# A change to a kernel

A Trainium2 kernel in raw Bass. Each change is traced through the code before it is run; then its result is given, and at the end why.

## The kernel

This version passes the check below. Parts that the changes do not touch are left out, as marked.

~~~python
from contextlib import ExitStack
import concourse.bass as bass
from concourse import mybir
F32 = mybir.dt.float32
F16 = mybir.dt.float16
BF16 = mybir.dt.bfloat16
U32 = mybir.dt.uint32
I32 = mybir.dt.int32
ALU = mybir.AluOpType
ACT = mybir.ActivationFunctionType
AX_X = mybir.AxisListType.X
P = 128
EPS = 1e-5
SLOPE = 0.1
TILES = 4
GROUP = TILES * P
SLOTS = 2
RING = 4
SPAN = 20
WARM = 12
TABLE_PARTS = 2
WINDOW = 448
PAD_DST = 1 << 14
MAX_COUNT = 256
PARTS = 3
def up(n, m):
    return -(-n // m)
def wait_from(eng, sem, count):
    if not isinstance(count, int) or count > 0:
        eng.wait_ge(sem, count)
def gnn_kernel(nc, n_edges, x_nat, x_t, src_cols, dst_rows, dst_cols, ea_t, W1n, b1n, W2n, b2n, W1e, b1e, W2e, b2e,
               res_w, dp_scale, gamma, beta, W1_t, b1, out):
    N, D = out.shape
    H = W1n.shape[1]
    FE = W1e.shape[0]
    HE = W1e.shape[1]
    BLKS = up(N, P)
    NP = BLKS * P
    GROUPS = src_cols.shape[1] // TILES
    ITERS = GROUPS // SLOTS
    LAST = up(n_edges, P) - (GROUPS - 1) * TILES
    LOOPS = GROUPS // RING - 1
    NWIN = up(N, WINDOW)
    MC = D + 1
    KEYS = BLKS * SPAN
    CB = 4
    CH = up(BLKS, CB)
    CHUNKS = [(CB * c, min(CB, BLKS - CB * c)) for c in range(CH)]
    BATCH = 5
    NBATCH = BLKS // BATCH
    PIECES = [(BATCH * n, BATCH) for n in range(NBATCH - 1)] + [(BLKS - BATCH, BATCH - 1), (BLKS - 1, 1)]
    LO, KEY, REL = range(3)
    assert 0 < LAST <= TILES and NBATCH * BATCH == BLKS and KEYS <= 512 and NWIN * WINDOW <= NP
    with ExitStack() as ctx:
        def sem(name):
            return ctx.enter_context(nc.semaphore(name))
        def alloc(scope):
            return lambda name, shape, dt=F32: scope.enter_context(nc.sbuf_tensor(name, shape, dt))
        xt_table = nc.dram_tensor("xt_table", [NP, D], F32, kind="Internal")
        hw_table = nc.dram_tensor("hw_table", [NP, D], F32, kind="Internal")
        base_dram = nc.dram_tensor("base_dram", [1, GROUPS], F32, kind="Internal")
        span_dram = nc.dram_tensor("span_dram", [1, GROUPS], F32, kind="Internal")
        sb = alloc(ctx)
        w1e_bd = sb("w1e_bd", [P, 2, P])
        w2e_bd = sb("w2e_bd", [P, P])
        b2e_rows = sb("b2e_rows", [PARTS, TILES, D], BF16)
        ones_row = sb("ones_row", [PARTS, P], BF16)
        ones_col = sb("ones_col", [P, 1])
        b1e_sb = sb("b1e_sb", [P, 1])
        b1e_up = sb("b1e_up", [P, 1])
        b1e_lo = sb("b1e_lo", [P, 1])
        b2n_bc = sb("b2n_bc", [P, D])
        gam_bc = sb("gam_bc", [P, D])
        bet_bc = sb("bet_bc", [P, D])
        b1_bc = sb("b1_bc", [P, D])
        rw_bc = sb("rw_bc", [P, 2])
        scl = sb("scl", [P, 1])
        wab = sb("wab", [D, 2, D])
        ident = sb("ident", [P, P])
        eps_sb = sb("eps_sb", [P, 1])
        iota_k = sb("iota_k", [P, 512], F16)
        iota_s = sb("iota_s", [P, SPAN])
        flags = sb("flags", [P, 2], I32)
        zero_col = sb("zero_col", [P, 1])
        unused = sb("unused", [P, 1])
        aggT = sb("aggT", [MC, NP])
        early = ExitStack()
        eb = alloc(early)
        xT = eb("xT", [D, NP])
        hidT = eb("hidT", [H, NP])
        xt_sb = eb("xt_sb", [P, BLKS, D])
        rows_i = eb("rows_i", [ITERS, SLOTS, GROUP], I32)
        rows_f = eb("rows_f", [ITERS, SLOTS, GROUP])
        w1n_sb = eb("w1n_sb", [D, H])
        w2n_sb = eb("w2n_sb", [H, D])
        b1n_sb = eb("b1n_sb", [H, 1])
        b1n_lo = eb("b1n_lo", [H, 1])
        dst_i = eb("dst_i", [P, GROUPS * TILES], I32)
        low = eb("low", [ITERS, SLOTS])
        high = eb("high", [ITERS, SLOTS])
        base_bc = eb("base_bc", [P, GROUPS])
        span_bc = eb("span_bc", [P, GROUPS])
# ... lines 103 to 120 left out
        A = sb("A", [P, BLKS, NP], BF16)
        EARLY_BLKS = 9
        MLP_BLKS = 2 * NP * 4 // (NP * 2)
        ROW_BLKS = (2 * NP * 4 + BLKS * D * 4 + 2 * SLOTS * GROUP * 4) // (NP * 2)
        assert 4 * (2 * NP + BLKS * D + 2 * SLOTS * GROUP + 3 * GROUPS * TILES + 2 * GROUPS + H + D + 10 * D + 16) <= EARLY_BLKS * NP * 2
        loop = ExitStack()
        lb = alloc(loop)
# ... lines 128 to 140 left out
        tb = alloc(ctx)
        x_sb = tb("x_sb", [P, BLKS, D])
        x1_sb = tb("x1_sb", [P, BLKS, D])
        parts = tb("parts", [P, BLKS, PARTS, D], BF16)
        sq = tb("sq", [P, 2, BATCH, D])
        res = tb("res", [P, BATCH, D])
        x1T = tb("x1T", [D, BATCH, P])
        stat = tb("stat", [P, 2, 4, BATCH])
        rdeg = tb("rdeg", [P, BLKS])
        heavy = tb("heavy", [P, BLKS])
        n_heavy = tb("n_heavy", [1, 1])
        X_FIRST = BATCH * (GROUPS * TILES // (BATCH * D))
        ps = ctx.enter_context(nc.psum_tensor("ps", [P, 8, 512], F32))
# ... lines 154 to 159 left out
        EARLY_PAIRS = 4
        NEAR_BANKS = (0, 1, 6, 7, 2, 3, 4, 5)
        zeroed = sem("zeroed")
        consts = sem("consts")
        first_loaded = sem("first_loaded")
        second_loaded = sem("second_loaded")
        rest_loaded = sem("rest_loaded")
        src_loaded = sem("src_loaded")
# ... lines 168 to 174 left out
        node_act = sem("node_act")
        node_mm = sem("node_mm")
        node_sum = sem("node_sum")
        table_written = sem("table_written")
        span_found = sem("span_found")
        span_written = sem("span_written")
        span_back = sem("span_back")
# ... lines 182 to 234 left out
        part_mid = sem("part_mid")
        parts_ready = sem("parts_ready")
        heavy_found = sem("heavy_found")
        heavy_counted = sem("heavy_counted")
        near_done = sem("near_done")
        near_used = sem("near_used")
        out_ready = sem("out_ready")
        out_written = sem("out_written")
        block = ctx.enter_context(nc.Block())
        def row(ap, nb=BATCH):
            return ap.rearrange("p (a d) -> p a d", a=1).to_broadcast([P, nb, D])
        def a_words(b0, b1):
            return A[:, b0:b1, :].rearrange("p b n -> p (b n)").bitcast(U32)
        CONSTS = 16 * 9
        REST = 16 * 7
        def steps(eng, step):
            for g in range(RING):
                step(g, g, 0)
            with eng.Fori(1, LOOPS) as i:
                for j in range(RING):
                    step(RING * i + j, j, i)
            for g in range(RING * LOOPS, GROUPS):
                step(g, g % RING, g // RING)
        def exists(g):
            return not isinstance(g, int) or g < GROUPS
        def tiles_of(g):
            return LAST if isinstance(g, int) and g == GROUPS - 1 else TILES
        def row_of(v, n):
            return v.rearrange("(a d) -> a d", a=1).to_broadcast([P, n])
        def natural(table):
            return table[:, :].rearrange("(b p) d -> p b d", p=P)
        def lin_of():
            return ps[:, 4:6, :].rearrange("p a n -> p (a n)")[:, 0:BATCH * 2 * D].rearrange("p (b h d) -> p b h d", h=2, d=D)
        def x1t_of():
            return ps[0:D, 2:4, :].rearrange("p a n -> p (a n)")[:, 0:BATCH * P].rearrange("p (b n) -> p b n", n=P)
        def near_of(b):
            half = (b % 2) * 256
            return ps[:, NEAR_BANKS[b // 2 % len(NEAR_BANKS)], half:half + PARTS * D]
        def blocks_of(pair):
            return range(2 * pair, min(2 * pair + 2, BLKS))
        def x1_of(n):
            return x1_sb[:, n * BATCH:(n + 1) * BATCH, :] if 0 <= n < NBATCH else None
        def back_of(n):
            return ps_t[n % 2][:, 0:BATCH * MC].rearrange("p (b c) -> p b c", c=MC)
        @block.sync
        def _(sp):
            cut = (CH + 1) // 2 * CB * P
            sp.dma_start(w1n_sb[:, :], W1n).then_inc(first_loaded, 16)
            sp.dma_start(b1n_sb[:, :], b1n.rearrange("(h a) -> h a", a=1)).then_inc(first_loaded, 16)
            sp.dma_start(xT[:, 0:cut], x_t[:, 0:cut]).then_inc(first_loaded, 16)
            sp.dma_start(w2n_sb[:, :], W2n).then_inc(second_loaded, 16)
            sp.dma_start(b2n_bc[:, :], row_of(b2n, D)).then_inc(second_loaded, 16)
            sp.dma_start(xT[:, cut:NP], x_t[:, cut:NP]).then_inc(second_loaded, 16)
            sp.dma_start(src_sb[:, :], src_cols).then_inc(src_loaded, 16)
            sp.dma_start(dst_i[:, :], dst_cols).then_inc(dst_loaded, 16)
            sp.wait_ge(zeroed, 1)
            for q in range(4):
                sp.dma_start(w1e_bd[q * FE:(q + 1) * FE, q // 2, (q % 2) * HE:(q % 2 + 1) * HE], W1e).then_inc(consts, 16)
            for q in range(2):
                sp.dma_start(w2e_bd[q * HE:(q + 1) * HE, q * D:(q + 1) * D], W2e).then_inc(consts, 16)
                sp.dma_start(b1e_sb[q * HE:(q + 1) * HE, :], b1e.rearrange("(h a) -> h a", a=1)).then_inc(consts, 16)
            sp.dma_start(b2e_sb[:, :, :], b2e.rearrange("(a k d) -> a k d", a=1, k=1).to_broadcast([PARTS, TILES, D])).then_inc(consts, 16)
            for j in range(RING):
                sp.dma_start(ea[:, j, :], ea_t[:, j * P:(j + 1) * P]).then_inc(ea_landed[j], 16)
            sp.wait_ge(span_found, 2)
            sp.dma_start(base_dram[:, :].rearrange("a (i j) -> (a i) j", j=SLOTS), low[:, :]).then_inc(span_written, 16)
            sp.dma_start(span_dram[:, :].rearrange("a (i j) -> (a i) j", j=SLOTS), high[:, :]).then_inc(span_written, 16)
            sp.wait_ge(span_written, 32)
            sp.dma_start(base_bc[:, :], base_dram[:, :].to_broadcast([P, GROUPS])).then_inc(span_back, 16)
            sp.dma_start(span_bc[:, :], span_dram[:, :].to_broadcast([P, GROUPS])).then_inc(span_back, 16)
            sp.dma_start(gam_bc[:, :], row_of(gamma, D)).then_inc(rest_loaded, 16)
            sp.dma_start(bet_bc[:, :], row_of(beta, D)).then_inc(rest_loaded, 16)
            sp.dma_start(b1_bc[:, :], row_of(b1, D)).then_inc(rest_loaded, 16)
            sp.dma_start(rw_bc[:, 0:1], row_of(res_w, 1)).then_inc(rest_loaded, 16)
            sp.dma_start(rw_bc[:, 1:2], row_of(dp_scale, 1)).then_inc(rest_loaded, 16)
            for half in range(2):
                sp.dma_start(wab[:, half, :], W1_t[half * D:(half + 1) * D, :]).then_inc(rest_loaded, 16)
            def load_ahead(g, j, turn):
                if exists(g + RING):
                    sp.wait_ge(h_done, g + 1)
                    sp.dma_start(ea[:, j, :], ea_t[:, bass.ds((g + RING) * P, P)]).then_inc(ea_landed[j], 16)
            steps(sp, load_ahead)
            sp.wait_ge(idx_ready, GROUPS)
            sp.dma_start(x_sb[:, 0:X_FIRST, :], x_nat[0:X_FIRST * P, :].rearrange("(b p) d -> p b d", p=P)).then_inc(x_first_back, 16)
            sp.wait_ge(sums_done, 1)
            sp.dma_start(x_sb[:, X_FIRST:BLKS, :], x_nat[X_FIRST * P:NP, :].rearrange("(b p) d -> p b d", p=P)).then_inc(x_back, 16)
            for n, (b0, nb) in enumerate(PIECES):
                sp.wait_ge(out_ready, n + 1)
                whole = min(nb, N // P - b0)
                if whole:
                    sp.dma_start(out[b0 * P:(b0 + whole) * P, :].rearrange("(b p) d -> p b d", p=P),
                                 x_sb[:, b0:b0 + whole, :]).then_inc(out_written, 16)
                if whole < nb:
                    full = (b0 + whole) * P
                    sp.dma_start(out[full:N, :], x_sb[0:N - full, b0 + whole, :]).then_inc(out_written, 16)
            sp.wait_ge(out_written, 16 * len(PIECES))
        def gather_group(table, index, rows, landed, g, j):
            for k in range(tiles_of(g)):
                nc.gpsimd.indirect_dma_start(
                    out=rows[:, j, k, :], out_offset=None, in_=table[:, :],
                    in_offset=bass.IndirectOffsetOnAxis(ap=index[:, j, k:k + 1], axis=0)).then_inc(landed[j], 16)
        @block.gpsimd
        def _(pool):
            links = [0]
            def pool_link(ins):
                links[0] += 1
                ins.then_inc(pool_chain, 1)
                pool.wait_ge(pool_chain, links[0])
            nc.gpsimd.iota(iota_k[:, :], pattern=[[1, 512]], base=0, channel_multiplier=0,
                           allow_small_or_imprecise_dtypes=True).then_inc(iotas, 1)
            nc.gpsimd.iota(iota_s[:, :], pattern=[[1, SPAN]], base=0, channel_multiplier=0,
                           allow_small_or_imprecise_dtypes=True).then_inc(iotas, 1)
            nc.gpsimd.memset(ident[:, :], 0.0).then_inc(idents, 1)
            pool.wait_ge(idents, 1)
            nc.gpsimd.affine_select(out=ident[:, :], in_=ident[:, :], compare_op=ALU.not_equal, fill=1.0,
                                    base=0, pattern=[[-1, P]], channel_multiplier=1).then_inc(idents, 1)
            nc.gpsimd.memset(a_words(EARLY_BLKS, BLKS), 0).then_inc(a_zero, 1)
            pool.wait_ge(table_written, 16 * TABLE_PARTS)
            def gather(g, j, turn):
                pool.wait_ge(idx_ready, g + 1)
                wait_from(pool, msgs_done, g - RING + 1)
                pool.sem_inc(slot_turns, 1)
                gather_group(xt_table, idx, xg, gathered, g, j)
            steps(pool, gather)
            pool.wait_ge(rest_loaded, REST)
            for n in range(NBATCH + 2):
                if n < NBATCH:
                    y = x1_of(n)
                    pool.wait_ge(normed, n + 1)
                    pool_link(nc.gpsimd.tensor_tensor(y, y, row(gam_bc[:, :]), ALU.mult))
                    pool_link(nc.gpsimd.tensor_tensor(y, y, row(bet_bc[:, :]), ALU.add))
                    nc.gpsimd.tensor_tensor(y, y, x_sb[:, n * BATCH:(n + 1) * BATCH, :], ALU.add).then_inc(rows_mixed, 1)
                if n >= 2:
                    y = x1_of(n - 2)
                    pool.wait_ge(root_added, n - 1)
                    nc.gpsimd.tensor_tensor(y, y, row(b1_bc[:, :]), ALU.add).then_inc(bias_added, 1)
            pool.wait_ge(flag_made, 2)
            fast = nc.gpsimd.value_load(flags[0:1, 1:2], min_val=0, max_val=1)
            with pool.If(fast == 0):
                pool.wait_ge(g_table_written, 16)
                def g_gather(g, j, turn):
                    pool.wait_ge(g_idx_ready, g + 1)
                    wait_from(pool, g_msgs, g - RING + 1)
                    pool.sem_inc(slot_turns, 1)
                    gather_group(hw_table, g_idx, g_xg, g_gathered, g, j)
                steps(pool, g_gather)
        @block.scalar
        def _(act):
# ... lines 383 to 386 left out
            for c, (b0, nb) in enumerate(CHUNKS):
                act.wait_ge(node_h, c + 1)
                nc.scalar.activation(hidT[:, b0 * P:(b0 + nb) * P], ps[:, c, 0:nb * P], ACT.Identity, bias=b1n_lo[:, 0:1],
                                     scale=SLOPE).then_inc(node_lo, 1)
            for t in range(TABLE_PARTS):
                c0, c1 = CH * t // TABLE_PARTS, CH * (t + 1) // TABLE_PARTS
                b0, b1 = CHUNKS[c0][0], sum(CHUNKS[c1 - 1])
                act.wait_ge(node_sum, c1)
# ... lines 395 to 397 left out
            def copy_idx(g, j, turn):
                wait_from(act, gathered[j], 16 * TILES * turn)
                nc.scalar.copy(idx[:, j, :], src_sb[:, bass.ds(g * TILES, TILES)]).then_inc(idx_ready, 1)
            def copy_keys(g, s):
                wait_from(act, oh_done, g - 1)
                nc.scalar.copy(keyf[:, s, :], keys[:, bass.ds(g * 3 * TILES, 3 * TILES)]).then_inc(keyf_ready, 1)
            def g_copy_key(layer, g, s):
                wait_from(act, g_rel_done[layer], NWIN * (g - 1))
                nc.scalar.copy(g_key[:, s, :], g_dst[:, bass.ds(g * TILES, TILES)]).then_inc(g_key_ready[layer], 1)
            def g_load(layer):
                act.dma_start(g_src[:, :], src_cols).then_inc(g_loaded[layer], 16)
                act.dma_start(g_dst_i[:, :], dst_cols).then_inc(g_loaded[layer], 16)
            def leaky(g, s):
                act.wait_ge(h_done, g + 1)
                wait_from(act, et_done, g - 1)
                z = ps_h[s].rearrange("p (a e) -> p a e", a=2)
                nc.scalar.activation(hT[:, s, 0, :, :], z, ACT.Relu, bias=b1e_up[:, 0:1], scale=1.0 - SLOPE)
                nc.scalar.activation(hT[:, s, 1, :, :], z, ACT.Identity, bias=b1e_lo[:, 0:1],
                                     scale=SLOPE).then_inc(leaky_done, 1)
            for j in range(RING):
                copy_idx(j, j, 0)
            act.wait_ge(node_mm, CH)
            act.wait_ge(node_act, CH)
            w = a_words(0, MLP_BLKS)
            nc.scalar.activation(w.bitcast(F32), zero_col[:, 0:1].to_broadcast([P, w.shape[1]]), ACT.Copy).then_inc(a_zero, 1)
            act.wait_ge(flag_made, 1)
            fast0 = nc.scalar.value_load(flags[0:1, 0:1], min_val=0, max_val=1)
            with act.If(fast0 == 1):
                for g in range(SLOTS):
                    copy_keys(g, g)
                    leaky(g, g)
                act.wait_ge(table_written, 16 * TABLE_PARTS)
                act.wait_ge(span_found, 2)
                w = a_words(MLP_BLKS, ROW_BLKS)
                nc.scalar.activation(w.bitcast(F32), zero_col[:, 0:1].to_broadcast([P, w.shape[1]]), ACT.Copy).then_inc(a_zero, 1)
                def ahead(g, j, turn):
                    if exists(g + RING):
                        copy_idx(g + RING, j, turn + 1)
                    if exists(g + SLOTS):
                        copy_keys(g + SLOTS, j % SLOTS)
                        leaky(g + SLOTS, j % SLOTS)
# ... lines 439 to 443 left out
                def g_ahead(g, j, turn):
                    g_copy_key(0, g, j % SLOTS)
                    leaky(g, j % SLOTS)
                    if exists(g + RING):
                        copy_idx(g + RING, j, turn + 1)
                steps(act, g_ahead)
            def squares(count, which, y, nb=BATCH):
                act.wait_ge(summed, count)
                nc.scalar.activation(sq[:, which, 0:nb, :], y, ACT.Square).then_inc(squared, 1)
            def roots(count, which, nb=BATCH):
                act.wait_ge(stat_ready, count)
                nc.scalar.activation(stat[:, which, 2, 0:nb], stat[:, which, 1, 0:nb], ACT.Sqrt, bias=eps_sb[:, 0:1],
                                     scale=1.0 / D).then_inc(root, 1)
            def x1_transposed(n):
                act.wait_ge(x1t_done, n + 1)
                wait_from(act, lin_done, n)
                nc.scalar.copy(x1T[:, :, :], x1t_of()).then_inc(x1t_copied, 1)
            def part_one(n):
                act.wait_ge(lin_done, n + 1)
                nc.scalar.copy(parts[:, n * BATCH:(n + 1) * BATCH, 0, :], lin_of()[:, :, 1, :]).then_inc(part_hi, 1)
            def part_two(n):
                act.wait_ge(part_res, n + 1)
                nc.scalar.copy(parts[:, n * BATCH:(n + 1) * BATCH, 1, :], res[:, :, :]).then_inc(part_mid, 1)
            nc.scalar.activation(unused[:, :], eps_sb[:, :], ACT.Sqrt)
            for n in range(NBATCH + 2):
                first, second, last = n < NBATCH, 1 <= n <= NBATCH, n >= 2
                count = (n if n < 1 else 2 * n - 1)
                rows, before = x1_of(n), x1_of(n - 1)
                if first:
                    squares(count + 1, 0, rows)
                if second:
                    squares(count + first + 1, 1, before)
                if first:
                    roots(count + 1, 0)
                if last:
                    part_one(n - 2)
                if second:
                    roots(count + first + 1, 1)
                if last:
                    part_two(n - 2)
                if second:
                    x1_transposed(n - 1)
            act.wait_ge(flag_made, 2)
            fast1 = nc.scalar.value_load(flags[0:1, 1:2], min_val=0, max_val=1)
            with act.If(fast1 == 0):
                g_load(1)
                act.wait_ge(g_table, 1)
                act.dma_start(natural(hw_table), x_sb[:, :, :]).then_inc(g_table_written, 16)
                act.wait_ge(g_ready[1], 1)
                def g_copies(g, j, turn):
                    wait_from(act, g_gathered[j], 16 * TILES * turn)
                    nc.scalar.copy(g_idx[:, j, :], g_src[:, bass.ds(g * TILES, TILES)]).then_inc(g_idx_ready, 1)
                    g_copy_key(1, g, j % SLOTS)
                steps(act, g_copies)
            for n, (b0, nb) in enumerate(PIECES):
                squares(2 * NBATCH + n + 1, 0, x_sb[:, b0:b0 + nb, :], nb)
                roots(2 * NBATCH + n + 1, 0, nb)
        @block.tensor
        def _(pe):
            pe.wait_ge(zeroed, 1)
            ones = msg[:, :, :, :].rearrange("p s k c -> p (s k c)")
            for _ in range(WARM):
                nc.tensor.matmul(ps[:, 7, 0:2 * P], ones[:, 0:P], ones[:, 0:2 * P], start=True, stop=True)
            def node_hidden(c):
                b0, nb = CHUNKS[c]
                nc.tensor.matmul(ps[:, c, 0:nb * P], w1n_sb[:, :], xT[:, b0 * P:(b0 + nb) * P], start=True,
                                 stop=True).then_inc(node_h, 1)
            def node_rows(c):
                b0, nb = CHUNKS[c]
                pe.wait_ge(node_act, c + 1)
                for t in range(nb):
                    mm = nc.tensor.matmul(ps[:, c, t * D:(t + 1) * D], hidT[:, (b0 + t) * P:(b0 + t + 1) * P], w2n_sb[:, :],
                                          start=True, stop=True)
                mm.then_inc(node_mm, 1)
            pe.wait_ge(first_loaded, 16 * 3)
            for c in range(CH):
                if c == (CH + 1) // 2:
                    pe.wait_ge(second_loaded, 16 * 3)
                node_hidden(c)
                if c == (CH + 1) // 2:
                    for before in range(c - 1):
                        node_rows(before)
                if c > (CH + 1) // 2:
                    node_rows(c - 2)
            node_rows(CH - 2)
            node_rows(CH - 1)
            pe.wait_ge(node_sum, CH)
            pe.wait_ge(consts, CONSTS)
            pe.wait_ge(zeroed, 1)
            pe.wait_ge(bias_ready, 4)
            def hidden(g, j, turn):
                sl = j % SLOTS
                pe.wait_ge(ea_landed[j], 16 * (turn + 1))
                wait_from(pe, leaky_done, g - 1)
                for a in range(2):
                    mm = nc.tensor.matmul(ps_h[sl][:, a * P:(a + 1) * P], w1e_bd[:, a, :], ea[:, j, :], start=True, stop=True)
                mm.then_inc(h_done, 1)
            def edge_rows(g, sl):
                wait_from(pe, msgs_done, g - 1)
                nc.tensor.matmul(ps_e[sl], ones_row[:, :], b2e_rows[:, :, :].rearrange("a k d -> a (k d)"), start=True, stop=False)
                pe.wait_ge(leaky_done, g + 1)
                for a in range(2):
                    for part in range(2):
                        mm = nc.tensor.matmul(ps_e[sl][:, a * P:(a + 1) * P], hT[:, sl, part, a, :], w2e_bd[:, :],
                                              start=False, stop=(a == 1 and part == 1))
                mm.then_inc(et_done, 1)
            def adjacency(g, sl):
                pe.wait_ge(oh_done, g + 1)
                wait_from(pe, a_added, g - 1)
                for k in range(TILES):
                    mm = nc.tensor.matmul(ps_a[sl], oh_lo[:, sl, k, :], oh_key[:, sl, k, :], start=(k == 0), stop=(k == TILES - 1))
                mm.then_inc(a_done, 1)
            def sums(g, sl):
                pe.wait_ge(msgs_done, g + 1)
                wait_from(pe, s_added, g - 1)
                for k in range(TILES):
                    mm = nc.tensor.matmul(ps_s[sl], msg[:, sl, k, :], oh_rel[:, sl, k, :], start=(k == 0), stop=(k == TILES - 1))
                mm.then_inc(s_done, 1)
            def g_windows(layer, rows, ready, g, sl):
                pe.wait_ge(ready, g + 1)
                for w in range(NWIN):
                    n = NWIN * g + w
                    b = (NWIN * sl + w) % 2
                    pe.wait_ge(g_oh_done[layer], n + 1)
                    wait_from(pe, g_added[layer], n - 1)
                    for k in range(TILES):
                        mm = nc.tensor.matmul(ps_w[b], rows[:, sl, k, :], g_oh[:, b, k, :], start=(k == 0), stop=(k == TILES - 1))
                    mm.then_inc(g_win_done[layer], 1)
            pe.wait_ge(flag_made, 1)
            fast0 = nc.tensor.value_load(flags[0:1, 0:1], min_val=0, max_val=1)
            with pe.If(fast0 == 1):
                hidden(0, 0, 0)
                hidden(1, 1, 0)
                adjacency(0, 0)
                edge_rows(0, 0)
                def step(g, j, turn):
                    sl, nx = j % SLOTS, (j + 1) % SLOTS
                    if exists(g + 1):
                        edge_rows(g + 1, nx)
                    sums(g, sl)
                    if exists(g + 1):
                        adjacency(g + 1, nx)
                    if exists(g + 2):
                        hidden(g + 2, (j + 2) % RING, turn + (j + 2) // RING)
                steps(pe, step)
            with pe.Else():
                def g_step(g, j, turn):
                    hidden(g, j, turn)
                    edge_rows(g, j % SLOTS)
                    g_windows(0, msg, msgs_done, g, j % SLOTS)
                steps(pe, g_step)
            def back(n, done, used):
                if n >= 2:
                    pe.wait_ge(used, n - 1)
                for t in range(BATCH):
                    b = n * BATCH + t
                    mm = nc.tensor.transpose(ps_t[n % 2][:, t * MC:(t + 1) * MC], aggT[:, b * P:(b + 1) * P], ident[0:MC, 0:MC])
                mm.then_inc(done, 1)
            def linear(n):
                pe.wait_ge(x1_ready, n + 1)
                wait_from(pe, x1t_copied, n)
                for t in range(BATCH):
                    mm = nc.tensor.transpose(x1t_of()[:, t, :], x1_sb[:, n * BATCH + t, :], ident[:, :])
                mm.then_inc(x1t_done, 1)
                pe.wait_ge(x1t_copied, n + 1)
                wait_from(pe, lin_used, n)
                for t in range(BATCH):
                    mm = nc.tensor.matmul(lin_of()[:, t, :, :], x1T[:, t, :], wab[:, :, :], start=True, stop=True)
                mm.then_inc(lin_done, 1)
            pe.wait_ge(idents, 2)
            pe.wait_ge(rest_loaded, REST)
            pe.wait_ge(sums_done, 1)
            back(0, back_done, back_used)
            back(1, back_done, back_used)
            def neighbours(pair, h0, h1):
                for b in blocks_of(pair):
                    for hb in range(h0, h1):
                        mm = nc.tensor.matmul(near_of(b), A[:, hb, b * P:(b + 1) * P], parts[:, hb, :, :].rearrange("p s d -> p (s d)"),
                                              start=(hb == 0 and b == 2 * pair), stop=(hb == BLKS - 1 and b == blocks_of(pair)[-1]))
                return mm
            def rows(counts):
                for n in range(NBATCH):
                    if n + 2 < NBATCH:
                        back(n + 2, back_done, back_used)
                    linear(n)
                    if n == NBATCH - 2:
                        pe.wait_ge(heavy_found, NBATCH)
                        pe.wait_ge(lin_used, n)
                        nc.tensor.matmul(ps[0:1, 5, 256:256 + BLKS], ones_col[:, :], heavy[:, :], start=True,
                                         stop=True).then_inc(heavy_counted, 1)
                    if counts and n:
                        pe.wait_ge(parts_ready, n)
                        for pair in range(2):
                            neighbours(pair, (n - 1) * BATCH, n * BATCH)
                    if counts and n == NBATCH - 2:
                        pe.wait_ge(back_used, NBATCH)
                        for pair in range(2, EARLY_PAIRS):
                            neighbours(pair, 0, n * BATCH)
                    if counts and n == NBATCH - 1:
                        for pair in range(2, EARLY_PAIRS):
                            neighbours(pair, (n - 1) * BATCH, n * BATCH)
            fast0 = nc.tensor.value_load(flags[0:1, 0:1], min_val=0, max_val=1)
            with pe.If(fast0 == 1):
                rows(True)
            with pe.Else():
                rows(False)
            pe.wait_ge(flag_made, 2)
            fast1 = nc.tensor.value_load(flags[0:1, 1:2], min_val=0, max_val=1)
            with pe.If(fast1 == 1):
                pe.wait_ge(parts_ready, NBATCH)
                for pair in range(EARLY_PAIRS):
                    neighbours(pair, (NBATCH - 1) * BATCH, BLKS).then_inc(near_done, 1)
                for pair in range(EARLY_PAIRS, up(BLKS, 2)):
                    wait_from(pe, near_used, 2 * (pair - len(NEAR_BANKS) + 1))
                    neighbours(pair, 0, BLKS).then_inc(near_done, 1)
            with pe.Else():
                def g_step(g, j, turn):
                    g_windows(1, g_msg, g_msgs, g, j % SLOTS)
                steps(pe, g_step)
                pe.wait_ge(g_added[1], NWIN * GROUPS)
                for n in range(NBATCH):
                    back(n, g_back, g_back_used)
        @block.vector
        def _(dve):
            links = [0]
            def link(ins):
                links[0] += 1
                ins.then_inc(chain, 1)
                dve.wait_ge(chain, links[0])
            nc.vector.memset(w1e_bd[:, :, :], 0.0)
            nc.vector.memset(w2e_bd[:, :], 0.0)
            nc.vector.memset(ones_row[:, :], 1.0)
            nc.vector.memset(ones_col[:, :], 1.0)
            nc.vector.memset(zero_col[:, :], 0.0)
            nc.vector.memset(msg[:, :, :, :], 1.0)
            nc.vector.memset(eps_sb[:, :], EPS).then_inc(zeroed, 1)
            dve.wait_ge(rows_loaded, 16)
            nc.vector.tensor_reduce(low[:, :], rows_i[:, :, :], AX_X, ALU.min).then_inc(span_found, 1)
            link(nc.vector.scalar_tensor_tensor(out=rows_f[:, :, :], in0=rows_i[:, :, :], scalar=float(PAD_DST), in1=rows_i[:, :, :],
                                                op0=ALU.is_lt, op1=ALU.mult))
            nc.vector.tensor_reduce(high[:, :], rows_f[:, :, :], AX_X, ALU.max).then_inc(span_found, 1)
            nc.vector.memset(aggT[:, :], 0.0)
            dve.wait_ge(first_loaded, 16 * 3)
            nc.vector.tensor_scalar(b1n_lo[:, :], b1n_sb[:, :], SLOPE, None, ALU.mult).then_inc(bias_ready, 1)
            def node_leaky(c):
                b0, nb = CHUNKS[c]
                h = hidT[:, b0 * P:(b0 + nb) * P]
                dve.wait_ge(node_lo, c + 1)
                nc.vector.scalar_tensor_tensor(out=h, in0=ps[:, c, 0:nb * P], scalar=b1n_sb[:, 0:1], in1=h, op0=ALU.add,
                                               op1=ALU.max).then_inc(node_act, 1)
            def node_bias(c):
                b0, nb = CHUNKS[c]
                dve.wait_ge(node_mm, c + 1)
                nc.vector.tensor_tensor(xt_sb[:, b0:b0 + nb, :], ps[:, c, 0:nb * D].rearrange("p (b d) -> p b d", d=D),
                                        row(b2n_bc[:, :], nb), ALU.add).then_inc(node_sum, 1)
            for c in range((CH + 1) // 2 + 1):
                node_leaky(c)
            dve.wait_ge(second_loaded, 16 * 3)
            for c in range(CH):
                node_bias(c)
                if c + (CH + 1) // 2 + 1 < CH:
                    node_leaky(c + (CH + 1) // 2 + 1)
            dve.wait_ge(src_loaded, 16)
            nc.vector.tensor_scalar(hi_i[:, :], src_sb[:, :], 7, None, ALU.arith_shift_right)
            link(nc.vector.tensor_scalar(lo_i[:, :], src_sb[:, :], P - 1, None, ALU.bitwise_and))
            kv = keys[:, :].rearrange("p (g c k) -> p g c k", c=3, k=TILES)
            tiles = "p (g k) -> p g k"
            nc.vector.tensor_copy(kv[:, :, LO, :], lo_i[:, :].rearrange(tiles, k=TILES))
            dve.wait_ge(consts, CONSTS)
            nc.vector.tensor_scalar(b1e_lo[:, :], b1e_sb[:, :], SLOPE, None, ALU.mult).then_inc(bias_ready, 1)
            nc.vector.tensor_scalar(b1e_up[:, :], b1e_sb[:, :], 1.0 - SLOPE, None, ALU.mult).then_inc(bias_ready, 1)
            dve.wait_ge(idents, 2)
            link(nc.vector.tensor_copy(b2e_hi[:, :, :], b2e_sb[:, :, :]))
            link(nc.vector.tensor_tensor(b2e_sb[:, :, :], b2e_sb[:, :, :], b2e_hi[:, :, :], ALU.subtract))
            link(nc.vector.tensor_copy(b2e_mid[:, :, :], b2e_sb[:, :, :]))
            link(nc.vector.tensor_tensor(b2e_lo[:, :, :], b2e_sb[:, :, :], b2e_mid[:, :, :], ALU.subtract))
            link(nc.vector.tensor_scalar(b2e_rows[:, :, :], b2e_hi[:, :, :], ident[0:PARTS, 0:1], None, ALU.mult))
            link(nc.vector.scalar_tensor_tensor(out=b2e_rows[:, :, :], in0=b2e_mid[:, :, :], scalar=ident[0:PARTS, 1:2],
                                                in1=b2e_rows[:, :, :], op0=ALU.mult, op1=ALU.add))
            nc.vector.scalar_tensor_tensor(out=b2e_rows[:, :, :], in0=b2e_lo[:, :, :], scalar=ident[0:PARTS, 2:3],
                                           in1=b2e_rows[:, :, :], op0=ALU.mult, op1=ALU.add).then_inc(bias_ready, 1)
            dve.wait_ge(dst_loaded, 16)
            dve.wait_ge(span_back, 32)
            link(nc.vector.tensor_tensor(kv[:, :, REL, :], dst_i[:, :].rearrange(tiles, k=TILES),
                                         base_bc[:, :].rearrange("p (g a) -> p g a", a=1).to_broadcast([P, GROUPS, TILES]), ALU.subtract))
            nc.vector.scalar_tensor_tensor(out=kv[:, :, KEY, :], in0=hi_i[:, :].rearrange(tiles, k=TILES), scalar=float(SPAN),
                                           in1=kv[:, :, REL, :], op0=ALU.mult, op1=ALU.add)
            nc.vector.tensor_copy(base_i[:, :], base_bc[0:1, :])
            link(nc.vector.tensor_tensor(span_bc[:, :], span_bc[:, :], base_bc[:, :], ALU.subtract))
            link(nc.vector.tensor_reduce(widest[:, :], span_bc[:, :], AX_X, ALU.max))
            link(nc.vector.tensor_scalar(flags[:, 0:1], widest[:, :], float(SPAN), None, ALU.is_lt))
            dve.wait_ge(iotas, 2)
            nc.vector.sem_inc(flag_made, 1)
            def messages(g, j, turn):
                sl = j % SLOTS
                dve.wait_ge(et_done, g + 1)
                dve.wait_ge(gathered[j], 16 * TILES * turn + 16 * tiles_of(g))
                if fast:
                    wait_from(dve, s_done, g - 1)
                else:
                    wait_from(dve, g_win_done[0], NWIN * (g - 1))
                nc.vector.tensor_tensor(msg[:, sl, :, 0:D], ps_e[sl].rearrange("p (k d) -> p k d", d=D), xg[:, j, :, :],
                                        ALU.mult).then_inc(msgs_done, 1)
            def one_hots(g, sl):
                dve.wait_ge(keyf_ready, g + 1)
                wait_from(dve, a_done, g - 1)
                wait_from(dve, s_done, g - 1)
                kf = keyf[:, sl, :].rearrange("p (c k) -> p c k", c=3)
                for k in range(TILES):
                    nc.vector.tensor_scalar(oh_lo[:, sl, k, :], iota_k[:, 0:P], kf[:, LO, k:k + 1], None, ALU.is_equal)
                    nc.vector.tensor_scalar(oh_key[:, sl, k, :], iota_k[:, 0:KEYS], kf[:, KEY, k:k + 1], None, ALU.is_equal)
                nc.vector.tensor_tensor(oh_rel[:, sl, :, :], iota_s[:, :].rearrange("p (a s) -> p a s", a=1).to_broadcast([P, TILES, SPAN]),
                                        kf[:, REL, :].rearrange("p (k a) -> p k a", a=1).to_broadcast([P, TILES, SPAN]),
                                        ALU.is_equal).then_inc(oh_done, 1)
            def add_windows(g, sl):
                base = dve.value_load(base_i[0:1, bass.ds(g, 1)], min_val=0, max_val=N - 1)
                dve.wait_ge(a_done, g + 1)
                wait_from(dve, a_added, g)
                win = A[:, :, bass.ds(base, SPAN)]
                nc.vector.tensor_tensor(win, ps_a[sl].rearrange("p (b s) -> p b s", s=SPAN), win, ALU.add).then_inc(a_added, 1)
                dve.wait_ge(s_done, g + 1)
                wait_from(dve, s_added, g)
                seg = aggT[:, bass.ds(base, SPAN)]
                nc.vector.tensor_tensor(seg, ps_s[sl], seg, ALU.add).then_inc(s_added, 1)
            def g_window_sums(layer, g, sl):
                dve.wait_ge(g_key_ready[layer], g + 1)
                for w in range(NWIN):
# ... lines 771 to 778 left out
                    dve.wait_ge(g_win_done[layer], n + 1)
                    seg = aggT[:, w * WINDOW:(w + 1) * WINDOW]
                    wait_from(dve, g_added[layer], n - NWIN + 1)
                    nc.vector.tensor_tensor(seg, ps_w[b], seg, ALU.add).then_inc(g_added[layer], 1)
            def g_setup(layer):
                dve.wait_ge(g_loaded[layer], 32)
                nc.vector.tensor_copy(g_iota[:, :], iota_k[:, 0:WINDOW])
                nc.vector.tensor_copy(g_dst[:, :], g_dst_i[:, :]).then_inc(g_ready[layer], 1)
# ... lines 787 to 791 left out
                def step(g, j, turn):
                    messages(g, j, turn)
                    if exists(g + 1):
                        one_hots(g + 1, (j + 1) % SLOTS)
                    if isinstance(g, int) and g == 0:
                        dve.wait_ge(a_zero, 4)
                    add_windows(g, j % SLOTS)
# ... lines 799 to 804 left out
                def g_step(g, j, turn):
                    messages(g, j, turn)
                    g_window_sums(0, g, j % SLOTS)
# ... lines 808 to 810 left out
            def col(ap, nb=BATCH):
                return ap.rearrange("p (b a) -> p b a", a=1).to_broadcast([P, nb, D])
            def mark(ins):
                links[0] += 1
                ins.then_inc(chain, 1)
                return links[0]
            norms = [0]
            def norm_sum(y, which, ready, nb=BATCH):
                dve.wait_ge(chain, ready)
                return mark(nc.vector.tensor_reduce(stat[:, which, 0, 0:nb], y, AX_X, ALU.add))
            def norm_centre(y, which, ready, nb=BATCH):
                dve.wait_ge(chain, ready)
                norms[0] += 1
                nc.vector.scalar_tensor_tensor(out=y, in0=col(stat[:, which, 0, 0:nb], nb), scalar=-1.0 / D, in1=y,
                                               op0=ALU.mult, op1=ALU.add).then_inc(summed, 1)
                return norms[0]
            def norm_spread(which, norm, nb=BATCH):
                dve.wait_ge(squared, norm)
                nc.vector.tensor_reduce(stat[:, which, 1, 0:nb], sq[:, which, 0:nb, :], AX_X, ALU.add).then_inc(stat_ready, 1)
            def norm_inverse(which, norm, nb=BATCH):
                dve.wait_ge(root, norm)
                return mark(nc.vector.reciprocal(stat[:, which, 3, 0:nb], stat[:, which, 2, 0:nb]))
            def norm_scale(y, which, ready, nb=BATCH):
                dve.wait_ge(chain, ready)
                return nc.vector.tensor_tensor(y, y, col(stat[:, which, 3, 0:nb], nb), ALU.mult)
            def residual(n):
# ... lines 837 to 841 left out
                nc.vector.tensor_scalar(heavy[:, b0:b0 + BATCH].rearrange("p (b a) -> p b a", a=1), deg, float(MAX_COUNT), None,
                                        ALU.is_gt).then_inc(heavy_found, 1)
                clamped = mark(nc.vector.tensor_scalar(rd, deg, 1.0, None, ALU.max))
                dve.wait_ge(x_first_back, 16)
                if b0 + BATCH > X_FIRST:
# ... lines 847 to 852 left out
            def part_rest(n):
                y = x1_sb[:, n * BATCH:(n + 1) * BATCH, :]
                dve.wait_ge(part_hi, n + 1)
                wait_from(dve, parts_ready, n)
                nc.vector.tensor_tensor(res[:, :, :], lin_of()[:, :, 1, :], parts[:, n * BATCH:(n + 1) * BATCH, 0, :],
                                        ALU.subtract).then_inc(part_res, 1)
                nc.vector.tensor_tensor(y, lin_of()[:, :, 0, :], y, ALU.add).then_inc(root_added, 1)
                dve.wait_ge(root_added, n + 1)
                nc.vector.sem_inc(lin_used, 1)
            def part_last(n):
                dve.wait_ge(part_mid, n + 1)
                nc.vector.tensor_tensor(parts[:, n * BATCH:(n + 1) * BATCH, 2, :], res[:, :, :],
                                        parts[:, n * BATCH:(n + 1) * BATCH, 1, :], ALU.subtract).then_inc(parts_ready, 1)
            dve.wait_ge(rest_loaded, REST)
            link(nc.vector.tensor_tensor(scl[:, :], rw_bc[:, 0:1], rw_bc[:, 1:2], ALU.mult))
            for n in range(NBATCH + 2):
                first, second, last = n < NBATCH, 1 <= n <= NBATCH, n >= 2
                rows, before = x1_of(n), x1_of(n - 1)
                if first:
                    added = residual(n)
                    sum0 = norm_sum(rows, 0, added)
                if second:
                    dve.wait_ge(rows_mixed, n)
                    sum1 = norm_sum(before, 1, links[0])
                if first:
                    norm0 = norm_centre(rows, 0, sum0)
                if second:
                    norm1 = norm_centre(before, 1, sum1)
                if first:
                    norm_spread(0, norm0)
# ... lines 883 to 887 left out
                if second:
                    norm_scale(before, 1, norm_inverse(1, norm1)).then_inc(x1_ready, 1)
                if last:
                    part_last(n - 2)
                if n == NBATCH - 1:
                    dve.wait_ge(heavy_counted, 1)
                    link(nc.vector.tensor_reduce(n_heavy[:, :], ps[0:1, 5, 256:256 + BLKS], AX_X, ALU.add))
                    link(nc.vector.scalar_tensor_tensor(out=flags[0:1, 1:2], in0=n_heavy[:, :], scalar=0.0, in1=flags[0:1, 0:1],
                                                        op0=ALU.is_equal, op1=ALU.mult))
                    nc.vector.sem_inc(flag_made, 1)
            dve.wait_ge(bias_added, NBATCH)
            def finish(b0, nb, ready):
                y = x_sb[:, b0:b0 + nb, :]
                norm = norm_centre(y, 0, norm_sum(y, 0, ready, nb), nb)
                norm_spread(0, norm, nb)
                norm_scale(y, 0, norm_inverse(0, norm, nb), nb).then_inc(out_ready, 1)
            fast1 = dve.value_load(flags[0:1, 1:2], min_val=0, max_val=1)
            links_before, norms_before = links[0], norms[0]
            with dve.If(fast1 == 1):
                for b0, nb in PIECES:
                    for b in range(b0, b0 + nb):
                        dve.wait_ge(near_done, b // 2 + 1)
                        reduced = mark(nc.vector.tensor_reduce(x_sb[:, b, :], near_of(b).rearrange("p (s d) -> p d s", d=D),
                                                               AX_X, ALU.add))
                        dve.wait_ge(chain, reduced)
                        nc.vector.sem_inc(near_used, 1)
# ... lines 914 to 916 left out
            with dve.Else():
# ... lines 918 to 921 left out
                nc.vector.memset(g_msg[:, :, :, :], 1.0)
                link(nc.vector.memset(aggT[:, :], 0.0))
                g_setup(1)
                def rows_passed(g, j, turn):
                    dve.wait_ge(g_gathered[j], 16 * TILES * turn + 16 * tiles_of(g))
                    wait_from(dve, g_win_done[1], NWIN * (g - 1))
                    nc.vector.tensor_copy(g_msg[:, j % SLOTS, :, 0:D], g_xg[:, j, :, :]).then_inc(g_msgs, 1)
                    g_window_sums(1, g, j % SLOTS)
                steps(dve, rows_passed)
                for n in range(NBATCH):
                    dve.wait_ge(g_back, n + 1)
                    link(nc.vector.tensor_tensor(x_sb[:, n * BATCH:(n + 1) * BATCH, :], back_of(n)[:, :, 0:D],
# ... lines 934 to 938 left out
def kernel(x, src, dst, edge_attr_32, L0_gnn_W1n, L0_gnn_b1n, L0_gnn_W2n, L0_gnn_b2n, L0_gnn_W1e, L0_gnn_b1e,
# ... lines 940 to 945 left out
    N, D = x.shape
    E, FE = edges.shape
# ... lines 948 to 959 left out
    arrays = {
        "x_nat": x_pad, "x_t": np.ascontiguousarray(x_pad.T),
        "src_cols": np.ascontiguousarray(src_pad.reshape(-1, P).T),
        "dst_rows": dst_pad.reshape(-1, SLOTS * GROUP),
# ... lines 964 to 972 left out
    args = [nc.dram_tensor(k, a.shape, _mybir.dt.from_np(a.dtype), kind="ExternalInput").ap() for k, a in arrays.items()]
    args.append(nc.dram_tensor("out", (N, D), F32, kind="ExternalOutput").ap())
# ... lines 975 to 978 left out
~~~

## The check

Each version is built for the chip and then run in the instruction-level simulator with its race detector on. The run must end, and the outputs must be finite and agree with the reference within bounds. A version can fail by a data race, a semaphore race, a deadlock, NaN or inf, wrong values, a read of memory that it has not written, or a refusal by the build. The simulator fills memory that was never written with NaN and refuses most reads of bytes that still belong to an earlier tile.

## Change 1, to the kernel above

~~~diff
--- before.py
+++ after.py
@@ -17,8 +17,8 @@
 SLOTS = 2
 RING = 4
 SPAN = 20
-WARM = 12
-TABLE_PARTS = 2
+WARM = 6
+TABLE_PARTS = 4
 WINDOW = 448
 PAD_DST = 1 << 14
 MAX_COUNT = 256
@@ -50,6 +50,7 @@
     NBATCH = BLKS // BATCH
     PIECES = [(BATCH * n, BATCH) for n in range(NBATCH - 1)] + [(BLKS - BATCH, BATCH - 1), (BLKS - 1, 1)]
     LO, KEY, REL = range(3)
+    FIRST_NODES = (CH + 1) // 2 * CB * P
     assert 0 < LAST <= TILES and NBATCH * BATCH == BLKS and KEYS <= 512 and NWIN * WINDOW <= NP
     with ExitStack() as ctx:
         def sem(name):
@@ -278,13 +279,12 @@
             return ps_t[n % 2][:, 0:BATCH * MC].rearrange("p (b c) -> p b c", c=MC)
         @block.sync
         def _(sp):
-            cut = (CH + 1) // 2 * CB * P
             sp.dma_start(w1n_sb[:, :], W1n).then_inc(first_loaded, 16)
             sp.dma_start(b1n_sb[:, :], b1n.rearrange("(h a) -> h a", a=1)).then_inc(first_loaded, 16)
-            sp.dma_start(xT[:, 0:cut], x_t[:, 0:cut]).then_inc(first_loaded, 16)
+            sp.dma_start(xT[:, 0:FIRST_NODES], x_t[:, 0:FIRST_NODES]).then_inc(first_loaded, 16)
             sp.dma_start(w2n_sb[:, :], W2n).then_inc(second_loaded, 16)
             sp.dma_start(b2n_bc[:, :], row_of(b2n, D)).then_inc(second_loaded, 16)
-            sp.dma_start(xT[:, cut:NP], x_t[:, cut:NP]).then_inc(second_loaded, 16)
+            sp.dma_start(xT[:, FIRST_NODES:NP], x_t[:, FIRST_NODES:NP]).then_inc(second_loaded, 16)
             sp.dma_start(src_sb[:, :], src_cols).then_inc(src_loaded, 16)
             sp.dma_start(dst_i[:, :], dst_cols).then_inc(dst_loaded, 16)
             sp.wait_ge(zeroed, 1)
@@ -516,17 +516,13 @@
                                           start=True, stop=True)
                 mm.then_inc(node_mm, 1)
             pe.wait_ge(first_loaded, 16 * 3)
-            for c in range(CH):
-                if c == (CH + 1) // 2:
+            for c in range(CH + 2):
+                if c == 2:
                     pe.wait_ge(second_loaded, 16 * 3)
-                node_hidden(c)
-                if c == (CH + 1) // 2:
-                    for before in range(c - 1):
-                        node_rows(before)
-                if c > (CH + 1) // 2:
+                if c < CH:
+                    node_hidden(c)
+                if c >= 2:
                     node_rows(c - 2)
-            node_rows(CH - 2)
-            node_rows(CH - 1)
             pe.wait_ge(node_sum, CH)
             pe.wait_ge(consts, CONSTS)
             pe.wait_ge(zeroed, 1)
@@ -574,8 +570,8 @@
             with pe.If(fast0 == 1):
                 hidden(0, 0, 0)
                 hidden(1, 1, 0)
+                edge_rows(0, 0)
                 adjacency(0, 0)
-                edge_rows(0, 0)
                 def step(g, j, turn):
                     sl, nx = j % SLOTS, (j + 1) % SLOTS
                     if exists(g + 1):
@@ -642,6 +638,9 @@
                     if counts and n == NBATCH - 1:
                         for pair in range(2, EARLY_PAIRS):
                             neighbours(pair, (n - 1) * BATCH, n * BATCH)
+                        pe.wait_ge(parts_ready, NBATCH)
+                        for pair in range(EARLY_PAIRS):
+                            neighbours(pair, n * BATCH, BLKS).then_inc(near_done, 1)
             fast0 = nc.tensor.value_load(flags[0:1, 0:1], min_val=0, max_val=1)
             with pe.If(fast0 == 1):
                 rows(True)
@@ -650,9 +649,6 @@
             pe.wait_ge(flag_made, 2)
             fast1 = nc.tensor.value_load(flags[0:1, 1:2], min_val=0, max_val=1)
             with pe.If(fast1 == 1):
-                pe.wait_ge(parts_ready, NBATCH)
-                for pair in range(EARLY_PAIRS):
-                    neighbours(pair, (NBATCH - 1) * BATCH, BLKS).then_inc(near_done, 1)
                 for pair in range(EARLY_PAIRS, up(BLKS, 2)):
                     wait_from(pe, near_used, 2 * (pair - len(NEAR_BANKS) + 1))
                     neighbours(pair, 0, BLKS).then_inc(near_done, 1)
@@ -677,14 +673,14 @@
             nc.vector.memset(zero_col[:, :], 0.0)
             nc.vector.memset(msg[:, :, :, :], 1.0)
             nc.vector.memset(eps_sb[:, :], EPS).then_inc(zeroed, 1)
+            nc.vector.memset(aggT[:, :], 0.0)
             dve.wait_ge(rows_loaded, 16)
             nc.vector.tensor_reduce(low[:, :], rows_i[:, :, :], AX_X, ALU.min).then_inc(span_found, 1)
             link(nc.vector.scalar_tensor_tensor(out=rows_f[:, :, :], in0=rows_i[:, :, :], scalar=float(PAD_DST), in1=rows_i[:, :, :],
                                                 op0=ALU.is_lt, op1=ALU.mult))
-            nc.vector.tensor_reduce(high[:, :], rows_f[:, :, :], AX_X, ALU.max).then_inc(span_found, 1)
-            nc.vector.memset(aggT[:, :], 0.0)
             dve.wait_ge(first_loaded, 16 * 3)
             nc.vector.tensor_scalar(b1n_lo[:, :], b1n_sb[:, :], SLOPE, None, ALU.mult).then_inc(bias_ready, 1)
+            nc.vector.tensor_reduce(high[:, :], rows_f[:, :, :], AX_X, ALU.max).then_inc(span_found, 1)
             def node_leaky(c):
                 b0, nb = CHUNKS[c]
                 h = hidT[:, b0 * P:(b0 + nb) * P]
@@ -696,13 +692,13 @@
                 dve.wait_ge(node_mm, c + 1)
                 nc.vector.tensor_tensor(xt_sb[:, b0:b0 + nb, :], ps[:, c, 0:nb * D].rearrange("p (b d) -> p b d", d=D),
                                         row(b2n_bc[:, :], nb), ALU.add).then_inc(node_sum, 1)
-            for c in range((CH + 1) // 2 + 1):
-                node_leaky(c)
-            dve.wait_ge(second_loaded, 16 * 3)
-            for c in range(CH):
-                node_bias(c)
-                if c + (CH + 1) // 2 + 1 < CH:
-                    node_leaky(c + (CH + 1) // 2 + 1)
+            for c in range(CH + 2):
+                if c < CH:
+                    node_leaky(c)
+                if c == 2:
+                    dve.wait_ge(second_loaded, 16 * 3)
+                if c >= 2:
+                    node_bias(c - 2)
             dve.wait_ge(src_loaded, 16)
             nc.vector.tensor_scalar(hi_i[:, :], src_sb[:, :], 7, None, ALU.arith_shift_right)
             link(nc.vector.tensor_scalar(lo_i[:, :], src_sb[:, :], P - 1, None, ALU.bitwise_and))
~~~

### Trace

1. The diff, in order.
 - Constants: `WARM` 12→6 (matmuls into bank 7) and `TABLE_PARTS` 2→4 (parts of `xt_sb` to `xt_table`, count on `table_written`).
 - `cut` becomes `FIRST_NODES`, used by the two `xT` loads on `first_loaded` and `second_loaded`.
 - PE node loop: `node_hidden(c)` and `node_rows(c - 2)` interleave, touching banks 0..CH-1, `node_h`, `node_act` and `node_mm`.
 - PE prologue: `edge_rows(0, 0)` now precedes `adjacency(0, 0)`.
 - `rows(True)` gains the wait on `parts_ready` and the last parts of pairs 0..3 with `near_done`. The `fast1` block loses them.
 - DVE: the `aggT` memset moves up and the `high` reduce moves down.
 - DVE node loop: `node_leaky(c)` and `node_bias(c - 2)` interleave.

2. Sizes. `KEYS = BLKS * 20 <= 512` with BLKS a multiple of 5 allows 25. The value of N is not printed, so 25 is taken as the working case. Then CH = 7, NBATCH = 5, NP = 3200, and the chunks start at 0, 4, ..., 24, the last holding 1 block. `(CH + 1) // 2 * CB * P` = 2048 columns, as before. The helper is defined in `gnn_kernel`, so `_(sp)` sees it, and no printed use of `cut` remains.

3. WARM. Does anything read the bank-7 result? No reader is printed. The warm matmuls read `msg` after `zeroed`, and that increment sits on the memset after the one of `msg`. Fewer of them change no value.

4. TABLE_PARTS = 4. The bounds `CH * t // 4` give 0, 1, 3, 5, 7. The parts are chunks 0, 1-2, 3-4 and 5-6, or blocks 0-4, 4-12, 12-20 and 20-25. They are nonempty, disjoint and cover all 25. Each follows `act.wait_ge(node_sum, c1)` with c1 = 1, 3, 5, 7. Both printed waiters use `16 * TABLE_PARTS` = 64, a full total, so no partial DMA count is trusted. The DMA lines 395 to 397 are left out and are not guessed at. The layout of each part follows from b0 and b1.

5. Can the PE node loop read unloaded bytes? c = 0 and 1 read `xT` columns 0..1023, inside 2048, after `first_loaded` 48. At c = 2 PE waits for `second_loaded` 48, before any read of `w2n_sb` by `node_rows(0)` and before `node_hidden(4)` reads columns from 2048. SP issues those loads with no wait before them. Nothing is read early.

6. Can PE, ACT and DVE block each other?
 - First trips: PE issues hidden 0, 1, 2, then `node_rows(0)` waits for `node_act` 1. ACT needs `node_h` 1 and gives `node_lo` 1. DVE's `node_leaky(0)` gives `node_act` 1.
 - DVE order is leaky 0, 1, 2, bias 0, leaky 3, bias 1. Bias 0 needs `node_mm` 1, which needs `node_act` 1 and the `second_loaded` total. Leaky 3 needs `node_h` 4, and PE issues hidden 3 after rows 0.
 - Middle, c = 5: PE does hidden 5, then rows 3 on `node_act` 4. DVE has done leaky 3 before bias 2, and bias 2 needs `node_mm` 3 (rows 2, already issued at c = 4).
 - Last: at c = 7 and 8 PE does rows 5 and 6 on `node_act` 6 and 7. DVE does leaky 6 at its c = 6, before bias 4, which needs `node_mm` 5, issued at PE's c = 6 after hidden 6.
 ACT runs all `node_lo` steps before its table waits, and nothing in the node loop waits for a table part. No cycle forms.

7. Banks in that phase. PE writes bank c twice. `node_rows(c)` waits for `node_act` c+1, which follows DVE's read, which itself waited for `node_lo` c+1, ACT's read. `node_bias(c)` waits for `node_mm` c+1, on the last matmul into the bank. The other concurrent accesses are in other banks. Reuse by `hidden` stands behind `pe.wait_ge(node_sum, CH)`. `b2n_bc` is read after DVE's `second_loaded` wait at c == 2. The collision question closes.

8. Moved `aggT` memset. Who needs it finished? The first `seg` add and the transposes. DVE runs as a strict FIFO, but the Trainium skill warns that this alone does not make read-after-write safe. The following `link(...)` on the `rows_f` write waits for a later DVE instruction's completion, and many more links come before `add_windows`. `aggT` comes from `ctx`, not `early`, so no early tensor shares it. `zeroed` is attached before it and promises nothing about `aggT` to any printed waiter.

9. Moved `high` reduce. `rows_f` is complete by the link's wait. The `span_found` increments remain low then high, so SP's wait for 2 still covers both. ACT zeroes its part of the rows' region only after `span_found` 2, so the later read is protected there. The first `bias_ready` increment is still the one of `b1n_lo`. The delay waits for `first_loaded`, which depends on nothing from this path.

10. Prologue swap. Does `edge_rows(0, 0)` need something from `adjacency`? It waits for `leaky_done` 1. ACT's order is `copy_keys(0, 0)`, then `leaky(0, 0)`, needing `h_done` 1, already issued by `hidden(0, 0, 0)`. Then `adjacency` waits for `oh_done` 1, from keys copied earlier. DVE's first one-hots lie in left-out lines. The printed `messages(0)` needs `et_done` 1, now earlier. Its read of `ps_e[0]` may now overlap the write of `ps_a[0]`. The views are left out, but the steady loop already allows `messages(g+1)` beside `adjacency(g+1)` with the same slots. Each accumulation group also finishes before the next begins, so no `start` cuts an open one.

11. Moved final parts of pairs 0..3. At n = 4 PE has issued `linear(4)`, so `parts_ready` 5 needs DVE to run iterations 5 and 6. Their waits are on `part_hi`, `part_mid`, squares and roots from ACT, and on `rows_mixed`, and `bias_added` is Pool's. DVE's `heavy_counted` was served by PE at n = 3. None needs a PE instruction beyond `lin_done` 5, so the earlier wait does not deadlock.

12. Accumulation across the move. Pair 0 takes sources 0-5 at n = 1, 5-10 at n = 2, 10-15 at n = 3, 15-20 at n = 4 (`(n - 1) * BATCH, n * BATCH`), then `n * BATCH, BLKS` = 20-25 with `stop`. Pairs 2 and 3 take 0-15 at n = 3 after `back_used` 5, then 15-20, then 20-25. All 25 are taken once, with the single `start` at hb == 0 of the pair's first block. No new bank is used, only 0, 1, 6, 7.

13. What did the removed `parts_ready` wait also guard? Pairs 4..7 go to banks 2, 3, 4, 5, last used by `x1t_of` and `lin_of`. `x1t_copied` 5 was waited for in `linear(4)`. `parts_ready` 5 follows `part_hi`, `part_res` and `part_mid`, hence the ACT and DVE reads of banks 4-5. The same PE stream now passes that wait in `rows(True)`. Could `fast1 == 1` be reached by `rows(False)`? No: `in1=flags[0:1, 0:1], op0=ALU.is_equal, op1=ALU.mult` makes it 0 when the first flag is 0. The heavy count in bank 5 is read before `flag_made` 2, still waited for.

14. `near_done` reaches 4 earlier and pairs 4..12 raise it to 13. DVE waits for b // 2 + 1, in PE order, so count 1 is still pair 0. Pair 8 waits for `near_used` 2, the two blocks of pair 0. With fast0 = 1 and fast1 = 0 the four increments have no waiter in that branch. `g_windows` follows on the same PE queue, and DVE reads only after `g_win_done`. Nothing leaks into the result.

15. Weighing. No step leaves a fault. The riskiest new access is the PE write of banks 4 and 5 by pairs 6 and 7 without a local wait. It is closed by `pe.wait_ge(parts_ready, NBATCH)` in `rows(True)`, together with the flag product. The interleaved node loop is closed by its `node_act` and `node_mm` counts. What remains uncertain is the hidden table DMA lines and PSUM views. The forecast is a pass.

Verdict before the run: it passes the check (chance of passing: 92 in 100).

### Result

The version passed the check.

## Why change 1 passed

A near version failed with a data race:

~~~text
RaceCondition: Single-core race (core 0)
READ(w2n_sb) without proper synchronization with prior op WRITE(w2n_sb) that updates second_loaded to 16, but this READ only waited on second_loaded >= 0. The prior op is SDMA packets on HWDGE queue of SP (qSPDynamicHW) engines 0,1,2,3,4,5,6,7,8,9,10,11,12,13,14,15 (#3 on engine 0).
Prior Instruction I-55 :  SP DMACopy out=[dt.float32@w2n_sb_set:[[64, 128], [1, 64]]] in=[dt.float32@W2n_set:[[64, 128], [1, 64]]] queue=qSPDynamicHW mode=Copy oob_is_err=True cce_op=AluOpType.bypass single_packet=False ant_dge_precooked=True  update:S[second_loaded]+=16
[cut]
~~~

From that version to this one:

~~~diff
--- before.py
+++ after.py
@@ -518,5 +518,5 @@
             pe.wait_ge(first_loaded, 16 * 3)
             for c in range(CH + 2):
-                if c * CB * P == FIRST_NODES:
+                if c == 2:
                     pe.wait_ge(second_loaded, 16 * 3)
                 if c < CH:
~~~

The easiest thing to break was the second load. PE now reaches `node_rows(0)` at c = 2, and its matmuls read `w2n_sb`, which SP loads by a DMA that counts on `second_loaded`. Only `if c == 2: pe.wait_ge(second_loaded, 16 * 3)`, placed ahead of `node_rows(c - 2)`, orders that read. The value 48 is the full total of the three DMAs on that semaphore, so all have landed. The Trainium skill's DMA page gives the rule: only the full increment says that a DMA's data is there.

The near version waited under `c * CB * P == FIRST_NODES`. With 25 blocks (the trace's working case), that is 512c = 2048, so c = 4. This guards the `xT` columns from 2048 on, but `node_rows(0)` and `node_rows(1)` come first, at c = 2 and 3. The message says this: a READ of `w2n_sb` that "only waited on second_loaded >= 0", against I-55, SP's copy into `w2n_sb`. It does not print the reader. Likely it is the `node_rows(0)` matmul.

In the kernel before the change the wait at c = 4 was enough, because `node_rows` was first called after it. The c == 2 wait also comes before `node_hidden(4)`, so the later `xT` columns stay covered. DVE has its own wait at c == 2 before `node_bias(0)` reads `b2n_bc`.

On a chip. No chip run of this version is shown, and a pass in the simulator leaves that open.

The trace in hindsight. The forecast was right. Step 5 decided it: it placed the wait at c = 2 ahead of both `w2n_sb` in `node_rows(0)` and the `xT` columns from 2048. Step 15 ranked the PE write of banks 4 and 5 as riskiest, while the near version's run broke at the load that step 5 had closed. Step 2's 25 blocks are a working guess from `KEYS <= 512`, since N is not printed. Steps 4, 8 and 10 lean on left-out table DMA lines, allocations, first one-hots and PSUM views. The pass settles those for the simulator only. The branch with fast0 = 1 and fast1 = 0 in step 14 is not shown to have run.

To carry over. When a loop is re-pipelined so that a second stage starts earlier, place each load's wait by the first read of every buffer its semaphore covers, here the `w2n_sb` weights at c = 2, and not only by the buffer whose split point named the wait.
